# A change to a kernel

A Trainium2 kernel in raw Bass. Each change is traced through the code before it is run; then its result is given, and at the end why.

## The inputs

The reference program's inputs, by name, type and shape:

~~~text
x: float32 [625, 768]
src: int32 [10000]
dst: int32 [10000]
edge_type_4: int32 [10000]
L0_gnn_W1: float32 [4, 768, 768]
L0_gnn_root1: float32 [768, 768]
L0_gnn_b1: float32 [768]
L0_gnn_W2: float32 [4, 768, 768]
L0_gnn_root2: float32 [768, 768]
L0_gnn_b2: float32 [768]
L0_gnn_W3: float32 [4, 768, 768]
L0_gnn_root3: float32 [768, 768]
L0_gnn_b3: float32 [768]
L1_gnn_W1: float32 [768, 768]
L1_gnn_b1: float32 [768]
L1_gnn_W2: float32 [768, 768]
L1_gnn_b2: float32 [768]
L2_gnn_W1: float32 [768, 1024]
L2_gnn_a_src1: float32 [4, 256]
L2_gnn_a_dst1: float32 [4, 256]
L2_gnn_b1: float32 [1024]
L2_gnn_g1: float32 [1024]
L2_gnn_be1: float32 [1024]
L2_gnn_Wr1: float32 [768, 1024]
L2_gnn_br1: float32 [1024]
L2_gnn_W2: float32 [1024, 768]
L2_gnn_a_src2: float32 [1, 768]
L2_gnn_a_dst2: float32 [1, 768]
L2_gnn_b2: float32 [768]
L2_gnn_g2: float32 [768]
L2_gnn_be2: float32 [768]
L2_gnn_Wr2: float32 [1024, 768]
L2_gnn_br2: float32 [768]
L3_gnn_W1: float32 [768, 768]
L3_gnn_a_src1: float32 [8, 96]
L3_gnn_a_dst1: float32 [8, 96]
L3_gnn_b1: float32 [768]
L3_gnn_W2: float32 [768, 768]
L3_gnn_a_src2: float32 [1, 768]
L3_gnn_a_dst2: float32 [1, 768]
L3_gnn_b2: float32 [768]
~~~

## The kernel

This version passes the check below. Parts that the changes do not touch are left out, as marked.

~~~python
from contextlib import ExitStack
import concourse.bass as bass
from concourse import mybir
F32 = mybir.dt.float32
F32R = mybir.dt.float32r
BF16 = mybir.dt.bfloat16
FP16 = mybir.dt.float16
I32 = mybir.dt.int32
I16 = mybir.dt.int16
ALU = mybir.AluOpType
ACT = mybir.ActivationFunctionType
N = 625
D = 768
E = 10000
BP = 125
NB = N // BP
KC = D // 128
HW = 384
NREL = 4
RLAYERS = 3
PAIR_BASE = 4096
ET = E // BP
SWEEP = 27
CHUNKS = -(-ET // SWEEP)
ETP = SWEEP * CHUNKS
HID = 1024
HEADS2, C2 = 4, 256
HEADS3, C3 = 8, 96
WRING = 10
OH_RING = 3
RAW = 5
NEG = -1.0e30
LN_EPS = 1e-5
SLOPE = 0.2
L0_CHUNKS = 2 * KC * (NREL + 1)
PIECES1 = [(0, 384), (384, 384), (768, 256)]
PIECES = [(0, 384), (384, 384)]
K8 = HID // 128
def gemm_chunks(k, pieces):
    return k * len(pieces)
# ... lines 41 to 44 left out
NCHUNKS = BASE_L3 + 2 * gemm_chunks(KC, PIECES)
READ_ROWS = {(3, 0): 0, (4, 0): 1, (2, 1): 0}
ACT_SPLITS = (BASE_L2 + WRING - 1) // WRING * WRING
AHEAD = WRING - 1
# ... lines 49 to 75 left out
    def rows_col(self, h):
        return 2 * 512 if self.index == 2 and h == 0 else 5 * 512
    def free_count(self, i):
        last = [j for j in range(i) if self.banks[j] == self.banks[i]]
        return self.gemm0 + last[-1] + 1 if last else 0
    def used_count(self, h, k):
        return self.used0 + h * NB + k + 1 - h // self.per_group
# ... lines 83 to 86 left out
class Memory:
    def __init__(self, nc):
        base = (nc.sbuf_base + 63) // 64 * 64
        def at(name, shape, dt, offset):
            return nc.alloc_sbuf_tensor_at(name, shape, dt, offset=base + offset)
# ... lines 92 to 98 left out
        xn = x + 30016
        ah = xn + D * NB * 4
        al = ah + 50016
# ... lines 102 to 104 left out
        tail = bias + 9216
# ... lines 106 to 109 left out
        self.xh = at("xT_hi", [128, KC, N], F32R, x)
        self.xl = at("xT_lo", [128, KC, N], F32R, x + 15008)
        self.xn = at("x_nat", [128, NB, D], F32, xn)
        self.ah = at("adj_hi", [128, NREL, NB, N], F32R, ah)
        self.al = at("adj_lo", [128, NREL, NB, N], F32R, al)
        self.cnt = at("edge_counts", [128, NREL, NB, N], F32, al)
        self.ctot = at("counts_all", [128, NB, N], I16, ci)
        self.hh = at("h_hi", [128, 2, HW], F32R, h)
        self.hl = at("h_lo", [128, 2, HW], F32R, h + 2 * HW * 4)
        self.bias0 = at("rgcn_bias", [128, RLAYERS, D], F32, bias)
        self.sweep = at("sweep_sums", [128, 2, NB, N], I32, ah)
        self.odd = at("sweep_odd", [128, 2, N], I32, ah + 25024)
        self.oh_src = at("onehot_src", [128, OH_RING, N], BF16, ah + 30080)
        self.oh_dst = at("onehot_dst", [128, OH_RING, N], BF16, ah + 35136)
        self.iota = at("iota", [128, N], FP16, ah + 40192)
        edges = ah + 41472
        self.edges_i = at("edges_int", [128, 3, ET], I32, edges)
        self.src_f = at("src_f", [128, ETP], F32, edges + 960)
        self.dst_f = at("dst_f", [128, ETP], F32, edges + 1312)
        self.typ_f = at("typ_f", [128, ETP], F32, edges + 1664)
        self.val_f = at("val_f", [128, ETP], F32, edges + 2016)
        self.tmp_f = at("tmp_f", [128, ETP], F32, edges + 2368)
        self.dstp_f = at("dst_of_pair", [128, 2, ETP], F32, edges + 2720)
        self.inv = at("inv_degree", [128, NREL, N], F32, ah + 37504 + 2016)
        self.stats = at("ln_stats", [128, NB, 2, 6], F32, small)
        self.mv = at("ln_mean_var", [128, NB, 2], F32, small + 256)
        self.std = at("ln_std", [128, NB], F32, small + 320)
        self.dinv = at("gcn_dinv", [128, NB], F32, small + 384)
        self.deg = at("gcn_deg", [128, NB], F32, small + 448)
        self.xres = at("x_residual", [128, NB, D], F32, ah)
        self.ch = at("gcn_counts_hi", [128, NB, N], F32R, ah + 15360)
        self.cl = at("gcn_counts_lo", [128, NB, N], F32R, ah + 27904)
        self.cf = at("gcn_counts", [128, NB, N], F32, ah + 56416)
        self.bias1 = at("gcn_bias", [128, 2, D], F32, bias)
        self.diag = at("mask_diagonal", [128, BP], F32, ah + 68928)
        self.feat = at("features", [128, 1028 * NB], F32, ah + 15360)
        self.resid = at("residual_product", [128, NB, HID], F32, ah + 35936)
        self.prob = at("probs", [128, 5, N], F32, ah + 56416)
        self.score = at("scores", [128, 3, N], F32, ah + 68928)
# ... lines 149 to 165 left out
def program(nc, x, src, dst, etype, weights, rgcn_bias, gcn_bias, vec, out):
    ctx = ExitStack()
    with ctx:
        nc.disable_value_cache = True
        mem = Memory(nc)
        ps = ctx.enter_context(nc.psum_tensor("psum", [128, 8 * 512], F32))
        def sem(name):
            return ctx.enter_context(nc.semaphore(name))
# ... lines 174 to 187 left out
        adj_scaled = sem("adj_scaled")
        adj_hi_ready = sem("adj_hi_ready")
        adj_lo_ready = sem("adj_lo_ready")
# ... lines 191 to 202 left out
        out_done = sem("out_done")
        out_read = sem("out_read")
# ... lines 205 to 220 left out
        UNITS = 2 * NB
        T_L1 = UNITS * (1 + RLAYERS)
        H_LAYER = 2 * NREL * NB
        H_L1 = RLAYERS * H_LAYER
        TAIL = N - 512
        SWEEP_BANKS = [(5, 512, N), (6, 512, N)] + [(m, 0, 512) for m in range(NB)]
        XRES_AT, BIAS1_AT = 175, 190
        MASK_HALVES = ((0, 3 * BP), (3 * BP, N))
        def bank(b, a=0, e=512, p=BP):
            return ps[0:p, b * 512 + a:b * 512 + e]
        def rows(t, m, a, e):
            return t[0:BP, m, a:e]
        def nodes(m):
            return slice(m * BP, (m + 1) * BP)
        def unit(k, m, i):
            return [(c, m) for c in range(i * (k // 2), (i + 1) * (k // 2))]
        def unit_out(t, u):
            return t[:, u[0][0]:u[-1][0] + 1, nodes(u[0][1])]
        def unit_in(b, u):
            return ps[:, b * 512:b * 512 + len(u) * BP].rearrange("p (c n) -> p c n", c=len(u))
        def unit_bank(m, i):
            return 5 + (2 * m + i) % 3
# ... lines 243 to 264 left out
        T_Q = [T_L1 + (1 + i) * UNITS for i in range(4)]
        def score_pieces(off):
            for m in range(NB):
                a, e = off + m * BP, off + (m + 1) * BP
                cut = -(-(a + 1) // 512) * 512
                for p, q in ((a, min(e, cut)), (cut, e)):
                    if q > p:
                        yield m, p, q, p - a, q - a
        def feat(q, m, h0=0, h1=None):
            v = mem.feat[0:BP, 0:NB * q.heads * q.w].rearrange("p (m h w) -> p m h w", m=NB, h=q.heads)
            return v[:, m, h0:q.heads if h1 is None else h1, 0:q.c]
        def feat_flat(q, m, a, e):
            v = mem.feat[0:BP, 0:NB * q.heads * q.w].rearrange("p (m n) -> p m n", m=NB)
            return v[:, m, a:e]
        def features_of(q, piece):
            a, width = piece
            h, out = a // q.c, []
            while h * q.c < a + width:
                p, e = max(a, h * q.c), min(a + width, (h + 1) * q.c)
                out.append((h, p - h * q.c, e - h * q.c, p - a))
                h += 1
            return out
        def in_steps(*stages):
            for step in range(NB + max(lag for _, lag in stages)):
                for stage, lag in stages:
                    if 0 <= step - lag < NB:
                        stage(step - lag)
        @block.sync
        def _(sp):
            for i, v in enumerate((src, dst, etype)):
                sp.dma_start(mem.edges_i[0:BP, i, :], v.rearrange("(p t) -> p t", t=ET)).then_inc(edges_loaded, 16)
            sp.dma_start(mem.xn[0:BP, :, :], x.rearrange("(m p) d -> p m d", p=BP)).then_inc(x_loaded, 16)
            sp.dma_start(mem.bias0[0:BP, :, :].rearrange("p l d -> p (l d)"),
                         rgcn_bias.rearrange("(a l) d -> a (l d)", a=1).to_broadcast([BP, RLAYERS * D])
                         ).then_inc(bias_loaded, 16)
            def load(c, slot, first=False):
                if not first:
                    sp.wait_ge(w_lo_ready, c - RAW + 1)
                sp.dma_start(mem.raw[:, slot, :], weights[bass.ds(c, 1), :, :].rearrange("a p n -> p (a n)")
                             ).then_inc(raw_loaded[slot], 16)
            for c in range(RAW):
                load(c, c, first=True)
            with sp.Fori(1, XRES_AT // RAW) as i:
                for slot in range(RAW):
                    load(i * RAW + slot, slot)
            sp.wait_ge(agg_used, (2 * RLAYERS - 1) * (NREL * NB - 1) + 2 * NB)
            sp.dma_start(mem.xres[0:BP, :, :], x.rearrange("(m p) d -> p m d", p=BP)).then_inc(res_loaded, 16)
            with sp.Fori(XRES_AT // RAW, BIAS1_AT // RAW) as i:
                for slot in range(RAW):
                    load(i * RAW + slot, slot)
            sp.wait_ge(out_read, 10 * RLAYERS)
            sp.dma_start(mem.bias1[0:BP, :, :].rearrange("p l d -> p (l d)"),
                         gcn_bias.rearrange("(a l) d -> a (l d)", a=1).to_broadcast([BP, 2 * D])
# ... lines 318 to 329 left out
        def _(pool):
# ... lines 331 to 338 left out
            for r in (2, 3, 0, 1):
                nc.gpsimd.memset(mem.cnt[:, r, :, :], 0.0).then_inc(zeroed, 1)
            def split(c, slot, raw_slot, turn, first=False):
                if not first:
                    pool.wait_ge(w_used, c - WRING + 1)
                pool.wait_ge(raw_loaded[raw_slot], 16 * turn)
                pool.sem_inc(pool_turn, 1)
                nc.gpsimd.tensor_copy(mem.wh[:, slot, :], mem.raw[:, raw_slot, :]).then_inc(w_hi_ready, 1)
                pool.wait_ge(w_hi_ready, c + 1)
                nc.gpsimd.tensor_tensor(mem.wl[:, slot, :], mem.raw[:, raw_slot, :],
                                        mem.wh[:, slot, :].bitcast(F32), ALU.subtract).then_inc(w_lo_ready, 1)
            for c in range(WRING):
                split(c, c, c % RAW, c // RAW + 1, first=True)
            def split_loop(c0, c1):
                with pool.Fori(c0 // WRING, c1 // WRING) as i:
                    for j in range(WRING):
                        split(i * WRING + j, j, j % RAW, i * (WRING // RAW) + j // RAW + 1)
            def split_lo(c0, c1):
                for c in range(c0, c1):
                    pool.wait_ge(w_hi_ready, c + 1)
                    nc.gpsimd.tensor_tensor(mem.wl[:, c % WRING, :], mem.raw[:, c % RAW, :],
                                            mem.wh[:, c % WRING, :].bitcast(F32), ALU.subtract).then_inc(w_lo_ready, 1)
            split_loop(WRING, ACT_SPLITS)
            split_lo(ACT_SPLITS, Q0.end + AHEAD)
            pool.wait_ge(gemm_read, Q0.gemm0 + len(Q0.banks))
            pool.wait_ge(params_loaded, 16 * 4)
            for m in range(NB):
                r = mem.resid[0:BP, m, :]
                nc.gpsimd.tensor_tensor(r, r, mem.par[3][0:BP, :], ALU.add).then_inc(bias_added, 1)
            split_lo(Q0.end + AHEAD, Q1.end + AHEAD)
            pool.wait_ge(gemm_read, Q1.gemm0 + len(Q1.banks))
            pool.wait_ge(params_loaded, 16 * (6 + 4))
            for m in range(NB):
                r = mem.resid[0:BP, m, 0:D]
                nc.gpsimd.tensor_tensor(r, r, mem.par[3][0:BP, 0:D], ALU.add).then_inc(bias_added, 1)
                pool.wait_ge(bias_added, NB + 2 * m + 1)
                nc.gpsimd.tensor_tensor(r, r, mem.xres[0:BP, m, :], ALU.add).then_inc(bias_added, 1)
            split_lo(Q1.end + AHEAD, Q2.end + AHEAD)
            split_lo(Q2.end + AHEAD, NCHUNKS)
            pool.wait_ge(params_loaded, 16 * 18)
            for m in range(NB):
                r = mem.xres[0:BP, m, :]
                nc.gpsimd.tensor_tensor(r, r, mem.par[1][0:BP, 0:D], ALU.add).then_inc(res_biased, 1)
        @block.scalar
        def _(act):
            def turn_hi(u0, k, dst_hi, func, m):
                for i in range(2):
                    act.wait_ge(turned, u0 + (2 * m + i + 1))
                    u = unit(k, m, i)
                    nc.scalar.activation(unit_out(dst_hi, u), unit_in(unit_bank(m, i), u), func
                                         ).then_inc(xT_hi_ready, 1)
            def read_sweep(done, free, s):
                for j, (b, a, e) in enumerate(SWEEP_BANKS):
                    act.wait_ge(sweep_done, done + j + 1)
                    if j == 0:
                        act.wait_ge(decoded, free + 1)
                    if b == 5:
                        o, i = mem.sweep[0:BP, s, 0:4, 512:N], bank(5, 0, 4 * TAIL).rearrange("p (m n) -> p m n", m=4)
                    elif b == 6:
                        o, i = mem.sweep[0:BP, s, 4, 512:N], bank(6, 0, TAIL)
                    else:
                        o, i = mem.sweep[0:BP, s, b, 0:512], bank(b)
                    nc.scalar.activation(o, i, ACT.Copy).then_inc(sweep_read, 1)
            def h_hi(i, slot, scale=None):
                act.wait_ge(h_done, i + 1)
                if scale is None:
                    nc.scalar.activation(mem.hh[0:BP, slot, :], bank(5 + slot, 0, HW), ACT.Copy
                                         ).then_inc(h_hi_ready, 1)
                else:
                    nc.scalar.activation(mem.hh[0:BP, slot, :], bank(5 + slot, 0, HW), ACT.Copy, scale=scale
                                         ).then_inc(h_hi_ready, 1)
            for m in range(NB):
                turn_hi(0, KC, mem.xh, ACT.Copy, m)
            act.sem_inc(sweep_read, 1)
            with act.Fori(0, CHUNKS) as c:
                read_sweep(c * 14, c * 40, 0)
                read_sweep(c * 14 + 7, c * 40 + 20, 1)
            act.wait_ge(decoded, CHUNKS * 40 + 20 + 1)
            nc.scalar.activation(mem.ctot[0:BP, :, :], mem.cnt[0:BP, 0, :, :], ACT.Copy).then_inc(ctot_begun, 1)
            for r in range(NREL):
                act.wait_ge(adj_scaled, r + 1)
                nc.scalar.activation(mem.ah[0:BP, r, :, :], mem.cnt[0:BP, r, :, :], ACT.Copy).then_inc(adj_hi_ready, 1)
            with act.Fori(0, RLAYERS - 1) as l:
                for i in range(H_LAYER):
                    h_hi(l * H_LAYER + i, i % 2)
                for m in range(NB):
                    turn_hi(l * UNITS + UNITS, KC, mem.xh, ACT.Relu, m)
            for i in range(H_LAYER):
                h_hi((RLAYERS - 1) * H_LAYER + i, i % 2)
            def std(n):
                def stage(m):
                    act.wait_ge(var_ready[n], m + 1)
                    t = mem.std[0:BP, m:m + 1]
                    nc.scalar.activation(t, t, ACT.Sqrt).then_inc(std_ready[n], 1)
                return stage
            def norm(n, source, dest):
                def stage(m):
                    act.wait_ge(shift_ready[n], m + 1)
                    nc.scalar.activation(dest(m), source(m), ACT.Identity, bias=mem.shift[0:BP, m:m + 1],
                                         scale=mem.std[0:BP, m:m + 1]).then_inc(normed[n], 1)
                return stage
            def hi(t, k, dst, func=ACT.Copy):
                return lambda m: turn_hi(t, k, dst, func, m)
            def x_nat(m):
                return mem.xn[0:BP, m, :]
            def x_res(m):
                return mem.xres[0:BP, m, :]
            def gcn_hi(m):
                if m == 0:
                    act.wait_ge(out_read, RLAYERS * 10)
                nc.scalar.activation(mem.ch[0:BP, m, :], mem.cf[0:BP, m, :], ACT.Copy).then_inc(gcn_hi_ready, 1)
            def degree_root(m):
                if m == 0:
                    act.wait_ge(gdeg_ready, 1)
                    nc.scalar.activation(mem.deg[0:BP, :], mem.deg[0:BP, :], ACT.Sqrt).then_inc(gsqrt_ready, 1)
# ... lines 454 to 462 left out
            def load_row(name, row, width):
                act.dma_start(row[0:BP, 0:width],
                              vec[name].rearrange("(a n) -> a n", a=1).to_broadcast([BP, width])
                              ).then_inc(params_loaded, 16)
            chunks_split = [ACT_SPLITS]
            def split_hi(end):
                for c in range(chunks_split[0], min(end, NCHUNKS)):
                    act.wait_ge(raw_loaded[c % RAW], 16 * (c // RAW + 1))
                    act.wait_ge(w_used, c - WRING + 1)
                    nc.scalar.activation(mem.wh[:, c % WRING, :], mem.raw[:, c % RAW, :], ACT.Copy
                                         ).then_inc(w_hi_ready, 1)
                chunks_split[0] = max(chunks_split[0], min(end, NCHUNKS))
# ... lines 475 to 477 left out
                def read_rows(h):
                    act.wait_ge(rows_done, q.head0 + h + 1)
                    if h >= 2:
                        act.wait_ge(exp_done, 2 * (q.head0 + h - 1) * NB)
                    a = q.rows_col(h)
                    nc.scalar.activation(mem.rows[0:BP, h % 2, :], ps[0:BP, a:a + 2 * N], ACT.Copy
                                         ).then_inc(rows_read, 1)
# ... lines 485 to 549 left out
            def q1_out(m):
                return feat_flat(Q1, m, 0, D)
# ... lines 552 to 556 left out
            def elu_exp(m):
                act.wait_ge(part_read, (Q2.group0 + 1) * NB + m + 1)
                nc.scalar.activation(mem.feat[0:BP, m * D:(m + 1) * D], mem.resid[0:BP, m, 0:D], ACT.Exp
                                     ).then_inc(elu_out, 1)
# ... lines 561 to 566 left out
        def _(dve):
            steps = [0]
            def link(ins):
                steps[0] += 1
                ins.then_inc(vchain, 1)
                dve.wait_ge(vchain, steps[0])
            def turn_lo(u0, k, dst_hi, dst_lo, relu, m):
                for i in range(2):
                    dve.wait_ge(xT_hi_ready, u0 + (2 * m + i + 1))
                    u = unit(k, m, i)
                    o, i_, h = unit_out(dst_lo, u), unit_in(unit_bank(m, i), u), unit_out(dst_hi, u).bitcast(F32)
                    if relu:
                        ins = nc.vector.scalar_tensor_tensor(o, i_, 0.0, h, ALU.max, ALU.subtract)
                    else:
                        ins = nc.vector.tensor_tensor(o, i_, h, ALU.subtract)
                    ins.then_inc(xT_lo_ready, 1)
# ... lines 583 to 618 left out
            with dve.Fori(0, CHUNKS) as c:
                for p in range(2):
                    for t in range(SWEEP):
                        n, slot = p * SWEEP + t, (p * SWEEP + t) % OH_RING
                        dve.wait_ge(onehot_used, c * (2 * SWEEP) + max(n - OH_RING + 2, 0) + 1)
                        col = bass.ds(c * SWEEP + t, 1)
                        nc.vector.tensor_scalar(mem.oh_src[0:BP, slot, :], mem.iota[0:BP, :], mem.src_f[0:BP, col],
                                                mem.val_f[0:BP, col], ALU.is_equal, ALU.mult)
                        nc.vector.tensor_scalar(mem.oh_dst[0:BP, slot, :], mem.iota[0:BP, :], mem.dstp_f[0:BP, p, col],
                                                None, ALU.is_equal).then_inc(onehot_ready, 1)
                        if 2 <= t < 22:
                            if t == 2:
                                dve.wait_ge(zeroed, 2 * p + 2)
                                dve.wait_ge(sweep_read, c * 14 + 7 * p + 1)
                            decode(1 - p, t - 2, c * 40 + (20 * p + t - 2))
            dve.wait_ge(sweep_read, CHUNKS * 14 + 1)
            for k in range(20):
                decode(1, k, CHUNKS * 40 + k)
            def row3(ap):
                return ap.unsqueeze(1).to_broadcast([BP, NB, N])
            dve.wait_ge(decoded, CHUNKS * 40 + 20 + 1)
            for r in range(NREL):
                dve.wait_ge(degree_done, r + 1)
                nc.vector.tensor_scalar(mem.inv[0:BP, r, :], ps[0:BP, r * 1024:r * 1024 + N], 1.0, None, ALU.max
                                        ).then_inc(inv_ready, 1)
            dve.wait_ge(inv_ready, NREL)
            def inverse(r):
                inv = mem.inv[0:BP, r, :]
                link(nc.vector.reciprocal(inv, inv))
            def scale(r):
                c = mem.cnt[0:BP, r, :, :]
                if r:
                    link(nc.vector.tensor_tensor(mem.ctot[0:BP, :, :], mem.ctot[0:BP, :, :], c, ALU.add))
                nc.vector.tensor_tensor(c, c, row3(mem.inv[0:BP, r, :]), ALU.mult).then_inc(adj_scaled, 1)
            def adjacency_lo(r):
                dve.wait_ge(adj_hi_ready, r + 1)
                nc.vector.tensor_tensor(mem.al[0:BP, r, :, :], mem.cnt[0:BP, r, :, :],
                                        mem.ah[0:BP, r, :, :].bitcast(F32), ALU.subtract).then_inc(adj_lo_ready, 1)
            inverse(0)
            dve.wait_ge(ctot_begun, 1)
            scale(0)
            inverse(1)
            inverse(2)
            inverse(3)
            adjacency_lo(0)
            for r in range(1, NREL):
                scale(r)
                adjacency_lo(r)
            def h_lo(i, slot, scale=None):
                dve.wait_ge(h_hi_ready, i + 1)
                o, p, h = mem.hl[0:BP, slot, :], bank(5 + slot, 0, HW), mem.hh[0:BP, slot, :].bitcast(F32)
                if scale is None:
                    nc.vector.tensor_tensor(o, p, h, ALU.subtract).then_inc(h_lo_ready, 1)
                else:
                    nc.vector.scalar_tensor_tensor(o, p, scale, h, ALU.mult, ALU.subtract).then_inc(h_lo_ready, 1)
            def x_nat(m, a=0, e=D):
                return mem.xn[0:BP, m, a:e]
            def x_res(m, a=0, e=D):
                return mem.xres[0:BP, m, a:e]
            def stat(m, f, source):
                return nc.vector.bn_stats(mem.stats[0:BP, m, f, :], source)
            def var(n, m):
                link(nc.vector.bn_aggr(mem.mv[0:BP, m, :], mem.stats[0:BP, m, :, :]))
                nc.vector.tensor_scalar(mem.std[0:BP, m:m + 1], mem.mv[0:BP, m, 1:2], LN_EPS, None, ALU.add
                                        ).then_inc(var_ready[n], 1)
            def shift(n):
                def stage(m):
                    dve.wait_ge(std_ready[n], m + 1)
                    t = mem.std[0:BP, m:m + 1]
                    link(nc.vector.reciprocal(t, t))
                    nc.vector.scalar_tensor_tensor(mem.shift[0:BP, m:m + 1], mem.mv[0:BP, m, 0:1], -1.0, t,
                                                   ALU.mult, ALU.mult).then_inc(shift_ready[n], 1)
                return stage
            def lo(t, k=KC, relu=False):
                dst = (mem.xh, mem.xl) if k == KC else (mem.xh8, mem.xl8)
                return lambda m: turn_lo(t, k, *dst, relu, m)
            def res_first_half(m, bias_row):
                link(nc.vector.tensor_tensor(x_nat(m, 0, HW), x_nat(m, 0, HW), x_res(m, 0, HW), ALU.add))
                stat(m, 0, x_nat(m, 0, HW))
                link(nc.vector.tensor_tensor(x_res(m, HW), x_res(m, HW), bias_row, ALU.add))
            dve.wait_ge(bias_loaded, 16)
            with dve.Fori(0, RLAYERS - 1) as l:
                for f in range(2):
                    for i in range(H_LAYER // 2):
                        n = f * (H_LAYER // 2) + i
                        h_lo(l * H_LAYER + n, n % 2)
                    def summed(m):
                        dve.wait_ge(out_done, l * 10 + (f * NB + m + 1))
                        nc.vector.tensor_tensor(mem.xn[0:BP, m:m + 1, f * HW:(f + 1) * HW],
                                                bank(m, 0, HW).unsqueeze(1),
                                                mem.bias0[0:BP, bass.ds(l, 1), f * HW:(f + 1) * HW],
                                                ALU.add).then_inc(out_read, 1)
                    if f == 0:
                        for m in range(NB):
                            summed(m)
                    else:
                        in_steps((summed, 0), (lo(l * UNITS + UNITS, relu=True), 2))
            l = RLAYERS - 1
            for i in range(H_LAYER // 2):
                h_lo(l * H_LAYER + i, i % 2)
            for m in range(NB):
                dve.wait_ge(out_done, l * 10 + (m + 1))
                nc.vector.tensor_tensor(x_nat(m, 0, HW), bank(m, 0, HW), mem.bias0[0:BP, l, 0:HW], ALU.add
                                        ).then_inc(out_read, 1)
            for i in range(H_LAYER // 2):
                h_lo(l * H_LAYER + H_LAYER // 2 + i, i % 2)
                if i >= H_LAYER // 2 - NB:
                    dve.wait_ge(out_read, l * 10 + NB)
                    dve.wait_ge(res_loaded, 16)
                    m = i - (H_LAYER // 2 - NB)
                    res_first_half(m, mem.bias0[0:BP, l, HW:D])
                    link(nc.vector.tensor_copy(mem.cf[0:BP, m, :], mem.ctot[0:BP, m, :]))
                    v = mem.cf[0:BP, m, nodes(m)]
                    nc.vector.tensor_tensor(v, v, mem.ident[0:BP, 0:BP], ALU.add).then_inc(loops_added, 1)
            def rgcn_out(m):
                dve.wait_ge(out_done, l * 10 + (NB + m + 1))
                nc.vector.tensor_tensor(x_nat(m, HW), bank(m, 0, HW), x_res(m, HW), ALU.add).then_inc(out_read, 1)
                dve.wait_ge(out_read, l * 10 + (NB + m + 1))
                link(stat(m, 1, x_nat(m, HW)))
                var(0, m)
            def degrees(m):
                if m == 0:
                    dve.wait_ge(gdeg_done, 1)
                    nc.vector.tensor_copy(mem.deg[0:BP, :], bank(7, 0, NB)).then_inc(gdeg_ready, 1)
            def inverse_root(m):
                if m == 0:
                    dve.wait_ge(gsqrt_ready, 1)
                    nc.vector.reciprocal(mem.dinv[0:BP, :], mem.deg[0:BP, :]).then_inc(dinv_ready, 1)
            def gcn_lo(m):
                dve.wait_ge(gcn_hi_ready, m + 1)
                nc.vector.tensor_tensor(mem.cl[0:BP, m, :], mem.cf[0:BP, m, :], mem.ch[0:BP, m, :].bitcast(F32),
                                        ALU.subtract).then_inc(gcn_lo_ready, 1)
            in_steps((rgcn_out, 0), (shift(0), 1), (degrees, 2), (lo(T_L1 - UNITS), 3), (inverse_root, 4))
            dve.wait_ge(dinv_ready, 1)
# ... lines 753 to 769 left out
            def gcn_sums(layer, f, m, plus):
                n = RLAYERS * 10 + (layer * 2 + f) * NB + m + 1
                dve.wait_ge(out_done, n)
                nc.vector.scalar_tensor_tensor(x_nat(m, f * HW, (f + 1) * HW), bank(m, 0, HW), mem.dinv[0:BP, m:m + 1],
                                               plus, ALU.mult, ALU.add).then_inc(out_read, 1)
                return n
            for layer in range(2):
                for f in range(2):
                    for i in range(NB):
# ... lines 779 to 784 left out
                        if layer == 1 and f == 1:
                            dve.wait_ge(out_read, RLAYERS * 10 + 3 * NB)
                            res_first_half(i, mem.bias1[0:BP, 1, HW:D])
                    if f == 0:
# ... lines 789 to 793 left out
            def gcn_out(m):
                n = gcn_sums(1, 1, m, x_res(m, HW))
                dve.wait_ge(out_read, n)
                link(stat(m, 1, x_nat(m, HW)))
                var(1, m)
                if m == NB - 1:
                    nc.vector.tensor_copy(mem.cnt_loop[0:BP, :, :], mem.cf[0:BP, :, :]).then_inc(counts_kept, 1)
# ... lines 801 to 826 left out
                def largest(h, m):
                    if m == 0:
                        dve.wait_ge(max_row_done, q.head0 + h + 1)
                    done = (q.head0 + h) * NB + m
                    if h or m:
                        dve.wait_ge(max_done, done)
                    nc.vector.tensor_tensor_reduce(
                        out=mem.max_scratch[0:BP, :], in0=ps[0:BP, q.rows_col(h):q.rows_col(h) + N], in1=mask[0:BP, m, :], scale=1.0,
                        scalar=-3.0e38, op0=ALU.add, op1=ALU.max, accum_out=mem.al_max[0:BP, m, h:h + 1]
                    ).then_inc(max_done, 1)
                def columns(h):
                    dve.wait_ge(max_done, (q.head0 + h + 1) * NB)
                    u, m_, d = mem.al_sum[0:BP, :, h], mem.al_max[0:BP, :, h], mem.al_dst[0:BP, :, h]
                    link(nc.vector.tensor_tensor(u, m_, d, ALU.add))
                    link(nc.vector.scalar_tensor_tensor(m_, u, SLOPE, u, ALU.mult, ALU.max))
                    nc.vector.tensor_tensor(mem.row1[0:BP, :, h], d, m_, ALU.subtract)
                    nc.vector.scalar_tensor_tensor(mem.row2[0:BP, :, h], d, SLOPE, m_, ALU.mult, ALU.subtract
                                                   ).then_inc(cols_ready, 1)
                def probs(j):
                    dve.wait_ge(top_ready, P0 + j + 1)
                    if j >= q.ring:
                        h, k = (j - q.ring) // NB, (j - q.ring) % NB
                        if k == NB - 1 and (h + 1) % q.per_group == 0:
                            dve.wait_ge(part_done, (q.group0 + h // q.per_group + 1) * NB)
                        else:
                            dve.wait_ge(prob_used, q.used_count(h, k))
                    nc.vector.scalar_tensor_tensor(mem.prob[0:BP, j % q.ring, :], mem.score[0:BP, j % 3, :], 1.0,
                                                   cnt[0:BP, j % NB, :], ALU.min, ALU.mult).then_inc(prob_ready, 1)
                def tops(j):
                    dve.wait_ge(exp_done, 2 * (P0 + j + 1))
                    t = mem.score[0:BP, j % 3, :]
                    nc.vector.scalar_tensor_tensor(t, t, 1.0, flat[0:BP, j % 2, :], ALU.min, ALU.max
                                                   ).then_inc(top_ready, 1)
                def inverse_sums(i):
                    h, a, width, off = q.groups[i][0]
                    dve.wait_ge(part_done, (q.group0 + i + 1) * NB)
                    if a + width == (h + 1) * q.w:
                        n = q.per_group
                        z = ps[0:BP, 0:NB * 512].rearrange("p (m n) -> p m n", m=NB)[:, :, width - 1::q.w][:, :, 0:n]
                        link(nc.vector.tensor_scalar(mem.z[0:BP, :, 0:n], z, 1e-16, None, ALU.add))
                        link(nc.vector.reciprocal(mem.z[0:BP, :, 0:n], mem.z[0:BP, :, 0:n]))
                def read_group(i, m):
                    for j, (h, a, width, off) in enumerate(q.groups[i]):
                        if a + width == (h + 1) * q.w:
                            width -= 1
                        b0 = a - h * (q.w - q.c)
                        ins = nc.vector.scalar_tensor_tensor(dest(m, a, b0, width), bank(m, off, off + width),
                                                             mem.z[0:BP, m, j:j + 1], bias(m, b0, width),
                                                             ALU.mult, ALU.add)
                    ins.then_inc(part_read, 1)
# ... lines 877 to 910 left out
                def out(m):
                    read_group(last, m)
                    dve.wait_ge(part_read, (q.group0 + last) * NB + m + 1)
                in_steps((out, 0), *tail)
            def in_place(q):
                return lambda m, a, b0, width: feat_flat(q, m, a, a + width)
            def row_of(t):
                return lambda m, b0, width: t[0:BP, b0:b0 + width]
            def by_heads(row):
                return row[0:BP, 0:HID].rearrange("p (h c) -> p h c", h=HEADS2)
            def q0_stats(m):
                stat(m, 0, feat(Q0, m, 0, 2))
                link(stat(m, 1, feat(Q0, m, 2, 4)))
                var(2, m)
            def q0_out(m):
                t = feat(Q0, m)
                dve.wait_ge(normed[2], m + 1)
                link(nc.vector.tensor_tensor(t, t, by_heads(mem.par[1]), ALU.mult))
                link(nc.vector.tensor_tensor(t, t, by_heads(mem.par[2]), ALU.add))
                dve.wait_ge(bias_added, m + 1)
                nc.vector.scalar_tensor_tensor(t, t, 0.0, by_heads(mem.resid[:, m, :]), ALU.max, ALU.add
                                               ).then_inc(layer_ready, 1)
            attention(Q0, row_of(mem.par[0]), mem.par[0], mem.par[1], in_place(Q0), 4, 6,
                      [(q0_stats, 0), (shift(2), 1), (q0_out, 2), (lo(T_Q[1], K8), 3)])
            def q1_stats(n):
                def stage(m):
                    stat(m, 0, feat_flat(Q1, m, 0, HW))
                    link(stat(m, 1, feat_flat(Q1, m, HW, D)))
                    var(n, m)
                return stage
            def q1_out(m):
                t = feat_flat(Q1, m, 0, D)
                dve.wait_ge(normed[3], m + 1)
                link(nc.vector.tensor_tensor(t, t, mem.par[0][0:BP, 0:D], ALU.mult))
                link(nc.vector.tensor_tensor(t, t, mem.par0b[0:BP, :], ALU.add))
                dve.wait_ge(bias_added, NB + 2 * (m + 1))
                link(nc.vector.tensor_tensor(t, t, mem.resid[0:BP, m, 0:D], ALU.add))
# ... lines 948 to 950 left out
            def elu(m):
                dve.wait_ge(elu_out, m + 1)
                e, t = mem.feat[0:BP, m * D:(m + 1) * D], mem.resid[0:BP, m, 0:D]
                link(nc.vector.tensor_scalar(e, e, 1.0, -1.0, ALU.min, ALU.add))
                nc.vector.scalar_tensor_tensor(t, t, 0.0, e, ALU.max, ALU.add).then_inc(layer_ready, 1)
# ... lines 956 to 958 left out
            def last_bias(m, b0, width):
                dve.wait_ge(res_biased, m + 1)
                return x_res(m, b0, b0 + width)
            def last_stats(m):
                stat(m, 0, x_nat(m, 0, HW))
                link(stat(m, 1, x_nat(m, HW)))
                var(5, m)
# ... lines 966 to 969 left out
        def _(pe):
            def of(t):
                return lambda m, c: t[0:BP, m, c * 128:(c + 1) * 128]
            def turn(k, column, u0, m):
                for i in range(2):
                    if 2 * m + i >= 3:
                        pe.wait_ge(xT_lo_ready, u0 + (2 * m + i - 2))
                    b = unit_bank(m, i) * 512
                    for j, (c, _) in enumerate(unit(k, m, i)):
                        ins = nc.tensor.transpose(ps[:, b + j * BP:b + (j + 1) * BP], column(m, c),
                                                  mem.ident[0:BP, 0:BP])
                    ins.then_inc(turned, 1)
            def gemm_block(o, xh, xl, m, k, c, static, width, stop, owed=False):
                for j in range(k):
                    if m == 0:
# ... lines 985 to 994 left out
                return ins
            def aggregate(adj_h, adj_l, s, slot, i, start, stop, after_gemm, free=None):
                pe.wait_ge(h_lo_ready, i + 1)
                for m in range(NB):
                    if free is not None:
                        pe.wait_ge(out_read, free + m + 1)
                    o, ah, al = bank(m, 0, HW), adj_h[0:BP, s, nodes(m)], adj_l[0:BP, s, nodes(m)]
                    ins = nc.tensor.matmul(o, ah, mem.hl[0:BP, slot, :], start=start, stop=False, skip_group_check=True)
                    if after_gemm and m == 0:
                        ins.then_inc(w_used, 1)
                    nc.tensor.matmul(o, al, mem.hh[0:BP, slot, :], start=False, stop=False, skip_group_check=True)
                    ins = nc.tensor.matmul(o, ah, mem.hh[0:BP, slot, :], start=False, stop=stop, skip_group_check=True)
                    if stop:
                        ins.then_inc(out_done, 1)
                if not stop:
                    ins.then_inc(agg_used, 1)
            def agg1(layer, f, s, after_gemm):
                n = f * NB + s
                if layer == 0 and n == 0:
                    pe.wait_ge(gcn_lo_ready, NB)
                aggregate(mem.ch, mem.cl, s, n % 2, H_L1 + layer * 2 * NB + n, s == 0, s == NB - 1, after_gemm,
                          RLAYERS * 10 + layer * 10 if s == 0 and f else None)
            pe.wait_ge(consts_ready, 2)
            pe.wait_ge(x_loaded, 16)
            for m in range(NB):
                turn(KC, of(mem.xn), 0, m)
            pe.wait_ge(xT_lo_ready, UNITS)
            pe.sem_inc(onehot_used, 1)
            with pe.Fori(0, CHUNKS) as c:
# ... lines 1024 to 1043 left out
            for m in range(NB):
                pe.wait_ge(decoded, CHUNKS * 40 + 4 * (m + 1) + 1)
                for r in range(NREL):
                    for a, e in ((0, 512), (512, N)):
                        ins = nc.tensor.matmul(ps[0:BP, r * 1024 + a:r * 1024 + e], ones, mem.cnt[0:BP, r, m, a:e],
                                               start=(m == 0), stop=(m == NB - 1))
                    if m == NB - 1:
                        ins.then_inc(degree_done, 1)
            pe.wait_ge(inv_ready, NREL)
            def root(l, f, m):
                static = f * (L0_CHUNKS // 2)
                ins = gemm_block(bank(m, 0, HW), mem.xh, mem.xl, m, KC, l * L0_CHUNKS + static, static, HW, False)
                if m == NB - 1:
                    ins.then_inc(w_used, 1)
            def relations(l, f):
                static = f * (L0_CHUNKS // 2)
                c = l * L0_CHUNKS + static
                def agg(i, after_gemm):
                    r, s = i // NB, i % NB
                    if s == 0:
                        pe.wait_ge(adj_lo_ready, r + 1)
                    n = f * (H_LAYER // 2) + i
                    aggregate(mem.ah[:, r], mem.al[:, r], s, n % 2, l * H_LAYER + n, False,
                              i == H_LAYER // 2 - 1, after_gemm)
                for i in range(H_LAYER // 2):
                    r, s = i // NB, i % NB
                    n = f * (H_LAYER // 2) + i
                    if n >= 2:
                        pe.wait_ge(h_lo_ready, l * H_LAYER + (n - 1))
                    k0 = KC * (1 + r)
                    gemm_block(bank(5 + n % 2, 0, HW), mem.xh, mem.xl, s, KC, c + k0, static + k0, HW, True
                               ).then_inc(h_done, 1)
                    if i:
                        agg(i - 1, s == NB - 1)
                agg(H_LAYER // 2 - 1, False)
            def relational(l):
                relations(l, 0)
                for m in range(NB):
                    pe.wait_ge(out_read, l * 10 + (m + 1))
                    root(l, 1, m)
                relations(l, 1)
            for m in range(NB):
                root(0, 0, m)
            with pe.Fori(0, RLAYERS - 1) as l:
                relational(l)
                def turn_out(m):
                    pe.wait_ge(out_read, l * 10 + (NB + m + 1))
                    turn(KC, of(mem.xn), l * UNITS + UNITS, m)
                def next_root(m):
                    pe.wait_ge(xT_lo_ready, l * UNITS + (UNITS + 2 * (m + 1)))
                    root(l + 1, 0, m)
                in_steps((turn_out, 0), (next_root, 2))
            relational(RLAYERS - 1)
            def turn_normed(n, u0):
                def stage(m):
                    pe.wait_ge(normed[n], m + 1)
                    turn(KC, of(mem.xres), u0, m)
                return stage
# ... lines 1102 to 1112 left out
            def mask_row(n):
                m, half = n // 2, n % 2
                if n:
                    pe.wait_ge(mask_read, n)
                a, e = MASK_HALVES[half]
                for s in range(a // BP, e // BP):
                    ins = nc.tensor.matmul(bank(7, s * BP - a, s * BP - a + BP), mem.cf[0:BP, s, nodes(m)],
                                           mem.ident[0:BP, 0:BP], start=True, stop=True)
                ins.then_inc(mask_done, 1)
            for layer in range(2):
                if layer:
                    for m in range(NB):
                        pe.wait_ge(out_read, RLAYERS * 10 + NB + m + 1)
                        turn(KC, of(mem.xn), T_L1, m)
                for f in range(2):
                    c = BASE_L1 + (layer * 2 + f) * KC
                    for s in range(NB):
# ... lines 1130 to 1132 left out
                        elif layer:
                            pe.wait_ge(xT_lo_ready, T_L1 + UNITS)
                        if layer == 0:
                            mask_row(n)
                        gemm_block(bank(5 + n % 2, 0, HW), mem.xh, mem.xl, s, KC, c, c, HW, True).then_inc(h_done, 1)
                        if s:
                            agg1(layer, f, s - 1, s == NB - 1)
                    agg1(layer, f, NB - 1, False)
            def attention(q, xh, xl, u0, turn_block):
                n = len(q.pieces)
                owed = [False]
                def first_piece(m):
                    pe.wait_ge(xT_lo_ready, u0 + 2 * (m + 1))
                    gemm_block(bank(q.banks[m], 0, q.pieces[0][1]), xh, xl, m, q.k, q.chunk, q.chunk,
                               q.pieces[0][1], True).then_inc(gemm_done, 1)
                def chunk_step(piece, j):
                    c = q.chunk + piece * q.k + j
# ... lines 1150 to 1169 left out
                def broadcast_row(t, h, off):
                    for m, p, e, a, z in score_pieces(off):
                        ins = nc.tensor.matmul(ps[0:BP, p:e], t[0:BP, m, h:h + 1].to_broadcast([BP, BP]),
                                               mem.ident[0:BP, a:z], start=True, stop=True)
                        if owed[0] and m == 0:
                            ins.then_inc(w_used, 1)
                            owed[0] = False
                    return ins
                def max_row(h):
                    pe.wait_ge(al_ready, (q.head0 + h + 1) * 2 * NB)
                    if h:
                        pe.wait_ge(rows_read, q.head0 + h)
                    elif q.index == 2:
                        pe.wait_ge(gemm_read, q.gemm0 + NB)
                    else:
                        pe.wait_ge(gemm_read, q.gemm0 + NB * n)
                    if h == 1:
                        pe.wait_ge(gemm_read, q.gemm0 + NB * n)
                    broadcast_row(mem.al_src, h, q.rows_col(h)).then_inc(max_row_done, 1)
                def rows_of(h):
                    pe.wait_ge(cols_ready, q.head0 + h + 1)
                    broadcast_row(mem.row1, h, q.rows_col(h))
                    broadcast_row(mem.row2, h, q.rows_col(h) + N).then_inc(rows_done, 1)
# ... lines 1193 to 1235 left out
            def turn_q0(m):
                pe.wait_ge(layer_ready, m + 1)
                turn(K8, lambda m, c: feat_flat(Q0, m, c // 2 * Q0.w + c % 2 * 128,
                                                c // 2 * Q0.w + c % 2 * 128 + 128), T_Q[1], m)
            attention(Q1, mem.xh8, mem.xl8, T_Q[1], turn_q0)
            attention(Q2, mem.xh, mem.xl, T_Q[2], turn_normed(4, T_Q[2]))
            def turn_q2(m):
                pe.wait_ge(layer_ready, NB + m + 1)
                turn(KC, of(mem.resid), T_Q[3], m)
            attention(Q3, mem.xh, mem.xl, T_Q[3], turn_q2)
def lay_chunks(mats):
    import numpy as np
    out = []
    for w, pieces in mats:
        for a, width in pieces:
            for k in range(w.shape[0] // 128):
                c = np.zeros((128, HW), w.dtype)
                c[:, :width] = w[k * 128:(k + 1) * 128, a:a + width]
                out.append(c)
    return out
# ... lines 1256 to 1272 left out
VECTORS = ["L2_gnn_a_src1", "L2_gnn_a_dst1", "L2_gnn_b1", "L2_gnn_g1", "L2_gnn_be1", "L2_gnn_br1",
           "L2_gnn_a_src2", "L2_gnn_a_dst2", "L2_gnn_b2", "L2_gnn_g2", "L2_gnn_be2", "L2_gnn_br2",
           "L3_gnn_a_src1", "L3_gnn_a_dst1", "L3_gnn_b1", "L3_gnn_a_src2", "L3_gnn_a_dst2", "L3_gnn_b2"]
def kernel(**inputs):
# ... lines 1277 to 1290 left out
    aps = [nc.dram_tensor(name, a.shape, mybir.dt.from_np(a.dtype), kind="ExternalInput").ap()
           for name, a in arrays.items()]
    out = nc.dram_tensor("out_dram", (N, D), F32, kind="ExternalOutput").ap()
# ... lines 1294 to 1297 left out
~~~

## The check

Each version is built for the chip and then run in the instruction-level simulator with its race detector on. The run must end, and the outputs must be finite and agree with the reference within bounds. A version can fail by a data race, a semaphore race, a deadlock, NaN or inf, wrong values, a read of memory that it has not written, or a refusal by the build. The simulator fills memory that was never written with NaN and refuses most reads of bytes that still belong to an earlier tile. The race detector takes semaphore waits and drains, with what follows from them, as order. Queue order serves between TensorE's matmuls and transposes, except in the row-tile case below; on another engine it does not order a compute instruction's write after an earlier compute instruction's read, whatever the distance. It also counts as data races, when nothing orders them, two engines on one PSUM bank and 32-partition quadrant, reads included; two matmuls from different row tiles of one tiling mode into one bank and quadrant; and two Pool instructions in which different Q7 cores both read or both write the same 16 partitions, the cores being counted from each operand's start partition. A wait on an engine's compute instruction covers its earlier compute instructions. Most reads of SBUF or PSUM bytes last written under another tensor's name are refused, padding included.

## Change 1, to the kernel above

~~~diff
--- before.py
+++ after.py
@@ -130,7 +130,8 @@
         self.val_f = at("val_f", [128, ETP], F32, edges + 2016)
         self.tmp_f = at("tmp_f", [128, ETP], F32, edges + 2368)
         self.dstp_f = at("dst_of_pair", [128, 2, ETP], F32, edges + 2720)
-        self.inv = at("inv_degree", [128, NREL, N], F32, ah + 37504 + 2016)
+        self.inv = [at(f"inv_degree{r}", [128, N], F32, ah + 39520 + 2528 * r) for r in range(NREL - 1)]
+        self.inv.append(at("inv_degree3", [128, N], F32, tail))
         self.stats = at("ln_stats", [128, NB, 2, 6], F32, small)
         self.mv = at("ln_mean_var", [128, NB, 2], F32, small + 256)
         self.std = at("ln_std", [128, NB], F32, small + 320)
@@ -284,6 +285,9 @@
                 out.append((h, p - h * q.c, e - h * q.c, p - a))
                 h += 1
             return out
+        def blocks_at(step):
+            t = [0, 1] if step == 0 else [step + 1] if step + 1 < (NREL - 1) * NB else []
+            return [(1 + i // NB, i % NB) for i in t]
         def in_steps(*stages):
             for step in range(NB + max(lag for _, lag in stages)):
                 for stage, lag in stages:
@@ -415,10 +419,20 @@
                 read_sweep(c * 14 + 7, c * 40 + 20, 1)
             act.wait_ge(decoded, CHUNKS * 40 + 20 + 1)
             nc.scalar.activation(mem.ctot[0:BP, :, :], mem.cnt[0:BP, 0, :, :], ACT.Copy).then_inc(ctot_begun, 1)
-            for r in range(NREL):
-                act.wait_ge(adj_scaled, r + 1)
-                nc.scalar.activation(mem.ah[0:BP, r, :, :], mem.cnt[0:BP, r, :, :], ACT.Copy).then_inc(adj_hi_ready, 1)
-            with act.Fori(0, RLAYERS - 1) as l:
+            def adjacency_hi(r, m):
+                act.wait_ge(adj_scaled, r * NB + m + 1)
+                nc.scalar.activation(mem.ah[0:BP, r, m, :], mem.cnt[0:BP, r, m, :], ACT.Copy).then_inc(adj_hi_ready, 1)
+            for m in range(NB):
+                adjacency_hi(0, m)
+            for i in range(H_LAYER // 2):
+                h_hi(i, i % 2)
+                for r, m in blocks_at(i):
+                    adjacency_hi(r, m)
+            for i in range(H_LAYER // 2, H_LAYER):
+                h_hi(i, i % 2)
+            for m in range(NB):
+                turn_hi(UNITS, KC, mem.xh, ACT.Relu, m)
+            with act.Fori(1, RLAYERS - 1) as l:
                 for i in range(H_LAYER):
                     h_hi(l * H_LAYER + i, i % 2)
                 for m in range(NB):
@@ -639,31 +653,29 @@
             dve.wait_ge(decoded, CHUNKS * 40 + 20 + 1)
             for r in range(NREL):
                 dve.wait_ge(degree_done, r + 1)
-                nc.vector.tensor_scalar(mem.inv[0:BP, r, :], ps[0:BP, r * 1024:r * 1024 + N], 1.0, None, ALU.max
+                nc.vector.tensor_scalar(mem.inv[r][0:BP, :], ps[0:BP, r * 1024:r * 1024 + N], 1.0, None, ALU.max
                                         ).then_inc(inv_ready, 1)
             dve.wait_ge(inv_ready, NREL)
-            def inverse(r):
-                inv = mem.inv[0:BP, r, :]
+            def inverse(r, a=0, e=N):
+                inv = mem.inv[r][0:BP, a:e]
                 link(nc.vector.reciprocal(inv, inv))
-            def scale(r):
-                c = mem.cnt[0:BP, r, :, :]
+            def scale(r, m):
+                c = mem.cnt[0:BP, r, m, :]
                 if r:
-                    link(nc.vector.tensor_tensor(mem.ctot[0:BP, :, :], mem.ctot[0:BP, :, :], c, ALU.add))
-                nc.vector.tensor_tensor(c, c, row3(mem.inv[0:BP, r, :]), ALU.mult).then_inc(adj_scaled, 1)
-            def adjacency_lo(r):
-                dve.wait_ge(adj_hi_ready, r + 1)
-                nc.vector.tensor_tensor(mem.al[0:BP, r, :, :], mem.cnt[0:BP, r, :, :],
-                                        mem.ah[0:BP, r, :, :].bitcast(F32), ALU.subtract).then_inc(adj_lo_ready, 1)
+                    link(nc.vector.tensor_tensor(mem.ctot[0:BP, m, :], mem.ctot[0:BP, m, :], c, ALU.add))
+                nc.vector.tensor_tensor(c, c, mem.inv[r][0:BP, :], ALU.mult).then_inc(adj_scaled, 1)
+            def adjacency_lo(r, m):
+                dve.wait_ge(adj_hi_ready, r * NB + m + 1)
+                nc.vector.tensor_tensor(mem.al[0:BP, r, m, :], mem.cnt[0:BP, r, m, :],
+                                        mem.ah[0:BP, r, m, :].bitcast(F32), ALU.subtract).then_inc(adj_lo_ready, 1)
             inverse(0)
             dve.wait_ge(ctot_begun, 1)
-            scale(0)
+            for m in range(NB):
+                scale(0, m)
             inverse(1)
+            for m in range(NB):
+                adjacency_lo(0, m)
             inverse(2)
-            inverse(3)
-            adjacency_lo(0)
-            for r in range(1, NREL):
-                scale(r)
-                adjacency_lo(r)
             def h_lo(i, slot, scale=None):
                 dve.wait_ge(h_hi_ready, i + 1)
                 o, p, h = mem.hl[0:BP, slot, :], bank(5 + slot, 0, HW), mem.hh[0:BP, slot, :].bitcast(F32)
@@ -697,22 +709,36 @@
                 stat(m, 0, x_nat(m, 0, HW))
                 link(nc.vector.tensor_tensor(x_res(m, HW), x_res(m, HW), bias_row, ALU.add))
             dve.wait_ge(bias_loaded, 16)
-            with dve.Fori(0, RLAYERS - 1) as l:
-                for f in range(2):
-                    for i in range(H_LAYER // 2):
-                        n = f * (H_LAYER // 2) + i
-                        h_lo(l * H_LAYER + n, n % 2)
-                    def summed(m):
-                        dve.wait_ge(out_done, l * 10 + (f * NB + m + 1))
-                        nc.vector.tensor_tensor(mem.xn[0:BP, m:m + 1, f * HW:(f + 1) * HW],
-                                                bank(m, 0, HW).unsqueeze(1),
-                                                mem.bias0[0:BP, bass.ds(l, 1), f * HW:(f + 1) * HW],
-                                                ALU.add).then_inc(out_read, 1)
-                    if f == 0:
-                        for m in range(NB):
-                            summed(m)
-                    else:
-                        in_steps((summed, 0), (lo(l * UNITS + UNITS, relu=True), 2))
+            def rgcn_sums(l, f):
+                def stage(m):
+                    dve.wait_ge(out_done, l * 10 + (f * NB + m + 1))
+                    nc.vector.tensor_tensor(mem.xn[0:BP, m:m + 1, f * HW:(f + 1) * HW], bank(m, 0, HW).unsqueeze(1),
+                                            mem.bias0[0:BP, bass.ds(l, 1), f * HW:(f + 1) * HW], ALU.add
+                                            ).then_inc(out_read, 1)
+                return stage
+            def second_half(l):
+                for i in range(H_LAYER // 2, H_LAYER):
+                    h_lo(l * H_LAYER + i, i % 2)
+                in_steps((rgcn_sums(l, 1), 0), (lo(l * UNITS + UNITS, relu=True), 2))
+            waiting = []
+            for i in range(H_LAYER // 2):
+                h_lo(i, i % 2)
+                for r, m in waiting:
+                    adjacency_lo(r, m)
+                waiting = blocks_at(i)
+                for r, m in waiting:
+                    scale(r, m)
+                if i < NB:
+                    inverse(NREL - 1, i * BP, (i + 1) * BP)
+            for m in range(NB):
+                rgcn_sums(0, 0)(m)
+            second_half(0)
+            with dve.Fori(1, RLAYERS - 1) as l:
+                for i in range(H_LAYER // 2):
+                    h_lo(l * H_LAYER + i, i % 2)
+                for m in range(NB):
+                    rgcn_sums(l, 0)(m)
+                second_half(l)
             l = RLAYERS - 1
             for i in range(H_LAYER // 2):
                 h_lo(l * H_LAYER + i, i % 2)
@@ -1061,7 +1087,7 @@
                 def agg(i, after_gemm):
                     r, s = i // NB, i % NB
                     if s == 0:
-                        pe.wait_ge(adj_lo_ready, r + 1)
+                        pe.wait_ge(adj_lo_ready, (r + 1) * NB)
                     n = f * (H_LAYER // 2) + i
                     aggregate(mem.ah[:, r], mem.al[:, r], s, n % 2, l * H_LAYER + n, False,
                               i == H_LAYER // 2 - 1, after_gemm)
~~~

### Trace

1. The diff, hunk by hunk.
   - Memory: `inv` becomes four tensors. r = 0..2 sit at ah + 39520 + 2528r, r = 3 at `tail`.
   - `blocks_at(step)`: new index helper.
   - ACT: one `adjacency_hi` per (r, m), spread over the h_hi steps of layer 0. Layer 0 is peeled, and the loop is now `Fori(1, RLAYERS - 1)`.
   - DVE, first part: `inverse`, `scale` and `adjacency_lo` work per block. Relation 0 is done up front.
   - DVE, second part: relations 1..3 are interleaved with h_lo of the first half of layer 0. `rgcn_sums` and `second_half` replace the loop body.
   - PE: the wait on `adj_lo_ready` goes from r + 1 to (r + 1) * NB.

2. Bytes of `inv`. One relation of `ah` is 5 * 625 * 4 = 12500 bytes.
   - Relation 3 holds 37500..50000, and its block m starts at 37500 + 2500m.
   - inv0 is 39520..42020, inv1 is 42048..44548, inv2 is 44576..47076. They do not overlap each other.
   - All three lie in `ah` relation 3, so adjacency_hi(1, m) and (2, m), which write 12500..37500, miss them.
   - Old contents there are iota (40192..41442) and the edge arrays (41472..44840). `oh_dst` ends at 38886.

3. Can the first writes to `inv` hit iota or the edges while they are still read? DVE runs `dve.wait_ge(decoded, CHUNKS * 40 + 20 + 1)` and then `dve.wait_ge(degree_done, r + 1)`. The readers of iota and the `_f` columns are DVE instructions from before the final decodes, so the wait on `decoded` covers them. Every byte of inv0..inv2 that is read later is first written by the `ALU.max` instruction under its own name. The old tensor covered 39516..49516, which contains the new range.

4. Can ACT overwrite an `inv` still in use? adjacency_hi(3, 0) writes 37500..40000, which touches inv0. adjacency_hi(3, 1) writes 40000..42500 and reaches inv1, and (3, 2) and (3, 3) reach inv2.
   - adjacency_hi(3, 0) waits `adj_scaled >= 16`.
   - The 15th increment is scale(2, 4), the last reader of inv2. Its completion covers all of scale(0) and scale(1).
   - inv3 would be in danger, since scale(3, 1) reads it after adjacency_hi(3, 0) may have run. It is the one placed outside `ah`, at `tail`.

5. `tail` = bias + 9216, and bias0 takes 3 * 768 * 4 = 9216 bytes, so inv3 starts just past it. It takes 2500 bytes. The lines that place `ident`, the `small` arrays and other users of `tail` are partly left out (`__init__`), so a live neighbour can be neither shown nor ruled out. No printed line puts a tensor there, and a space total cannot be formed.

6. Block order. blocks_at(0) gives t = 0, 1, that is (1,0), (1,1). blocks_at(1) gives t = 2, (1,2). blocks_at(3) gives t = 4, (1,4). blocks_at(8) gives t = 9, (2,4). blocks_at(9) gives t = 10, (3,0). blocks_at(13) gives t = 14, (3,4). From step 14 the list is empty. All 15 blocks occur once, in order. Relation 0 supplies increments 1..5, so block (r, m) is increment 5r + m + 1, exactly what `r * NB + m + 1` waits for.

7. Is there a cycle between ACT and DVE?
   - ACT order: hi(0,0..4), h_hi(0), hi(1,0), hi(1,1), h_hi(1), hi(1,2), h_hi(2).
   - DVE order: scale(0,0..4), inverse(1), lo(0,0..4), inverse(2), h_lo(0), scale(1,0), scale(1,1), inverse of a piece, h_lo(1), lo(1,0), lo(1,1), scale(1,2).
   - h_lo(1) needs h_hi(1), which needs hi(1,1), which needs scale(1,1), issued before h_lo(1). lo(1,1) needs hi(1,1), which lies before h_hi(1).
   - Middle trip i = 8: scale(2,4) follows h_lo(8), ACT's hi(2,4) follows h_hi(8), and DVE's lo(2,4) follows h_lo(9). No backward edge.
   - Last trip: lo(3,4) is run at i = 14 from `waiting`. Trips 15..19 carry no block. The count ends at 20.

8. Does PE close a cycle? agg(i - 1) runs after gemm i.
   - agg(0) needs `adj_lo_ready` 5, given before h_lo(0) without help from h.
   - agg(5) runs after gemm 6 and needs 10. lo(1,4) follows h_lo(4), which needs only h_done 5.
   - agg(10) needs 15: lo(2,4) follows h_lo(9), while gemm 11 is already past.
   - agg(15) needs 20: lo(3,4) follows h_lo(14), and gemm 16 waited for h_lo 15.
   - Each is available before the agg that needs it. In f = 1 and in later layers the waits are already met.

9. Data order for the blocks.
   - PE reads `ah[:, r]` and `al[:, r]` after all five adjacency_lo of r. Each waits for its adjacency_hi, so ACT's writes are ordered before PE through DVE.
   - `al` and `cnt` share bytes. adjacency_lo(r, m) writes the 2500 bytes it reads, after ACT's read has signalled.
   - scale(r, m) reads `c` in a linked add into `ctot[m]`, then overwrites it. The link is a semaphore wait, which the race detector takes as order.
   - For r = 0 the overwrite of `cnt` waits for `ctot_begun`, which is also ACT's completed write of `ctot`.

10. inv3 reciprocal. The pieces 0:125 up to 500:625 are done at i = 0..4, each linked, and together cover 625. The first use is scale(3,0) at i = 9. inv1 is linked before scale(1,0) and inv2 before scale(2,0) at i = 4, since t = 5 belongs to step 4.

11. `link` counts in Python. Do the new links sit in a dynamic loop? `inverse` and `scale` are called only in straight-line code and in plain `range` loops. The remaining `Fori(1, 2)` body holds `h_lo`, `rgcn_sums` and `lo`, none of which calls `link`, so `vchain` matches `steps[0]`.

12. Peeled layer 0. ACT runs h_hi(0..39), then turn_hi(UNITS), and the old l = 0 value is l * UNITS + UNITS = 10. DVE runs h_lo 0..39. rgcn_sums(0,0) waits out_done 1..5, rgcn_sums(0,1) 6..10, and lo(10) has lag 2. The loop trip l = 1 uses offsets 40, 10 and 20. PE keeps `Fori(0, RLAYERS - 1)` with the same absolute values. `bass.ds(0, 1)` selects row 0 and keeps the 3-D shape.

13. PSUM. The degree sums in banks 0..7 are read before `inv_ready` reaches 4, and PE waits for that before `root`. The new ACT and DVE block work touches only SBUF. h_lo(i) on bank 5 + i % 2 still follows h_hi(i), and gemm n still waits for h_lo n - 1, so a delayed h_lo delays PE rather than colliding. `hh` slot i % 2 is rewritten after h_done i + 1, and that gemm follows agg(i - 2) on TensorE.

14. Operands. The new block instructions (`inverse`, `scale`, `adjacency_hi` and `adjacency_lo`) are plain 2-D `[125, 625]` or `[125, 125]` patterns in SBUF from partition 0, with the same dtypes as before. No quadrant mismatch arises, and offsets 39520 and 2528 are multiples of 4.

15. Weighing. Counts, cycles, aliasing and links all close. The riskiest new accesses are ACT's writes of `ah` relation 3 over inv0..inv2, closed by `act.wait_ge(adj_scaled, r * NB + m + 1)`, and inv3 at `tail`, whose neighbours are not printed. The forecast is a pass, with the remaining doubt on the bytes at `tail`.

Verdict before the run: it passes the check (chance of passing: 86 in 100).

### Result

The version passed the check.

## Why change 1 passed

A near version read memory that it had not written, or went out of bounds:

~~~text
RuntimeError: Attempt to read data for sbuf tensor inv_degree_76 (id: 33) accessed memory that's potentially conflicting with
  - adj_hi_57 (line 91, 
~~~

From that version to this one:

~~~diff
--- before.py
+++ after.py
@@ -131,5 +131,6 @@
         self.tmp_f = at("tmp_f", [128, ETP], F32, edges + 2368)
         self.dstp_f = at("dst_of_pair", [128, 2, ETP], F32, edges + 2720)
-        self.inv = at("inv_degree", [128, NREL, N], F32, ah + 37504 + 2016)
+        self.inv = [at(f"inv_degree{r}", [128, N], F32, ah + 39520 + 2528 * r) for r in range(NREL - 1)]
+        self.inv.append(at("inv_degree3", [128, N], F32, tail))
         self.stats = at("ln_stats", [128, NB, 2, 6], F32, small)
         self.mv = at("ln_mean_var", [128, NB, 2], F32, small + 256)
@@ -653,9 +654,9 @@
             for r in range(NREL):
                 dve.wait_ge(degree_done, r + 1)
-                nc.vector.tensor_scalar(mem.inv[0:BP, r, :], ps[0:BP, r * 1024:r * 1024 + N], 1.0, None, ALU.max
+                nc.vector.tensor_scalar(mem.inv[r][0:BP, :], ps[0:BP, r * 1024:r * 1024 + N], 1.0, None, ALU.max
                                         ).then_inc(inv_ready, 1)
             dve.wait_ge(inv_ready, NREL)
             def inverse(r, a=0, e=N):
-                inv = mem.inv[0:BP, r, a:e]
+                inv = mem.inv[r][0:BP, a:e]
                 link(nc.vector.reciprocal(inv, inv))
             def scale(r, m):
@@ -663,5 +664,5 @@
                 if r:
                     link(nc.vector.tensor_tensor(mem.ctot[0:BP, m, :], mem.ctot[0:BP, m, :], c, ALU.add))
-                nc.vector.tensor_tensor(c, c, mem.inv[0:BP, r, :], ALU.mult).then_inc(adj_scaled, 1)
+                nc.vector.tensor_tensor(c, c, mem.inv[r][0:BP, :], ALU.mult).then_inc(adj_scaled, 1)
             def adjacency_lo(r, m):
                 dve.wait_ge(adj_hi_ready, r * NB + m + 1)
~~~

The weakest place is the reciprocal rows inside `adj_hi`. Relation 3 of `ah` covers 37500..50000 and its block m starts at 37500 + 2500m. In the near version `inv` starts at ah + 39520, so row 3 is 47020..49520. `adjacency_hi(3, 3)` writes 45000..47500 and so overwrites 480 bytes of that row. `scale(3, 4)` still needs it: it follows `h_lo(13)`, which needs `h_hi(13)`, which ACT issues after `adjacency_hi(3, 3)`. The message names `inv_degree` read against `adj_hi`; the instruction is likely `scale(3, 4)`, since the message does not name it. The deciding rule comes from the check: most reads of bytes last written under another tensor's name are refused.

`self.inv.append(at("inv_degree3", [128, N], F32, tail))` takes row 3 out of `adj_hi`. Rows 0..2 may stay: `adjacency_hi(3, 0)` waits for `adj_scaled` 16, and increment 15, `scale(2, 4)`, is their last read. Before the change, one whole-relation `scale(3)` finished before ACT wrote relation 3, so the overlap was harmless. On a chip the near version would multiply by overwritten values; not run.

The trace in hindsight. The forecast was right; step 4 decided it, with the placement of `inv3` outside `ah`. Step 3 gives a false range, though its conclusion holds: "The old tensor covered 39516..49516"; 37504 + 2016 = 39520, so it covered 39520..49520. Step 4 misnames the pair in "scale(3,1) reads it after adjacency_hi(3,0) may have run": that write is 37500..40000 and misses row 3 at 47020..49520; the first overlap is `adjacency_hi(3, 3)` before `scale(3, 4)`. Step 5 rested on left-out lines about `tail`; the run shows no conflict there in the simulator. Step 3 also leans on `decode`, whose definition is left out.

To carry over. When a whole-tensor pass over aliased memory is split into blocks, recompute for each later block which operand bytes the earlier blocks' writes have already covered.
